# A change to a kernel

A Trainium2 kernel in raw Bass. Each change is traced through the code before it is run; then its result is given, and at the end why.

## The inputs

From the reference program:

~~~python
kernel_name = 'mk_conv_preact_d2_conv_nchw256_r2_41809a'
~~~

The reference program's inputs, by name, type and shape:

~~~text
x: float32 [16, 128, 32, 32]
L0_conv_g1: float32 [128]
L0_conv_w_qkv: float32 [384, 128]
L0_conv_mem_kv: float32 [2, 4, 32, 4]
L0_conv_w_out: float32 [128, 128]
L0_conv_b_out: float32 [128]
L0_conv_g2: float32 [128]
L1_conv_expert_weight: float32 [3, 128, 128, 3, 3]
L1_conv_rconv_w: float32 [16, 128]
L1_conv_rconv_b: float32 [16]
L1_conv_fc_w: float32 [384, 256]
L1_conv_fc_b: float32 [384]
~~~

## The kernel

This version passes the check below. Parts that the changes do not touch are left out, as marked.

~~~python
from contextlib import ExitStack
import concourse.bass as bass
from concourse import mybir
F32 = mybir.dt.float32
F32R = mybir.dt.float32r
ALU = mybir.AluOpType
ACT = mybir.ActivationFunctionType
AX = mybir.AxisListType
def attention_condconv_kernel(
    nc: bass.Bass,
    x: bass.AP,
    g1: bass.AP,
    w_qkv: bass.AP,
    mem_kv: bass.AP,
    w_out: bass.AP,
    b_out: bass.AP,
    g2: bass.AP,
    expert_weight: bass.AP,
    rconv_w: bass.AP,
    rconv_b: bass.AP,
    fc_w: bass.AP,
    fc_b: bass.AP,
    out: bass.AP,
):
    B, C, H, W = x.shape
    N = H * W
    NT = N // 128
    _, HEADS, DH, MEM = mem_kv.shape
    HID = HEADS * DH
    K, CO, _, KH, KW = expert_weight.shape
    TAPS = KH * KW
    RC = rconv_w.shape[0]
    SP = 4
    CELL = (H // SP) * (W // SP)
    RF = RC * SP * SP
    RCH = RF // 128
    GC = C // 32
    PH, PW = H + 2, W + 2
    HH = H // 2
    QKV = 3 * HID
    VEXT = HID + 2
    GN_EPS, NORM_MIN = 1e-5, 1e-12
# ... lines 43 to 46 left out
    with ctx:
        def sb(name, shape, dt=F32):
            return ctx.enter_context(nc.sbuf_tensor(name, shape, dt))
        def psum(name, shape):
            return ctx.enter_context(nc.psum_tensor(name, shape, F32))
        def sem(name):
            return ctx.enter_context(nc.semaphore(name))
# ... lines 54 to 78 left out
        rconv_bias = sb("rconv_bias", [128, RCH])
# ... lines 80 to 150 left out
        consts_loaded = sem("consts_loaded")
# ... lines 152 to 155 left out
        setup_dve = sem("setup_dve")
        setup_act = sem("setup_act")
        expert_tiles = sem("expert_tiles")
        experts_ready = sem("experts_ready")
# ... lines 160 to 180 left out
        ssq1_done = sem("ssq1_done")
        scale1_done = sem("scale1_done")
# ... lines 183 to 189 left out
        k_sub_done = sem("k_sub_done")
# ... lines 191 to 194 left out
        q_sub_done = sem("q_sub_done")
# ... lines 196 to 199 left out
        context_ps = sem("context_ps")
# ... lines 201 to 232 left out
        route_z_done = sem("route_z_done")
# ... lines 234 to 247 left out
        def tile(t):
            return slice(128 * t, 128 * t + 128)
        def half(h):
            return slice(512 * h, 512 * h + 512)
        def interior(pad, lo=0, hi=H):
            return pad[:, 1 + lo:1 + hi, 1:1 + W]
        def image(flat, lo=0, hi=H):
            return flat[:, lo * W:hi * W].rearrange("p (h w) -> p h w", w=W)
        def past(b, n):
            return not isinstance(b, int) or b >= n
        def slot_count(b, p):
            return 8 * (b - p) + 16
        FIRST, LAST = 4, B - 2
        def run_steps(eng, step):
            for t in range(FIRST):
                step(t, t % 2, True, t >= 1, t >= 2)
            with eng.Fori(FIRST, LAST - 1, 2) as i:
                step(i, 0, True, True, True)
                step(i + 1, 1, True, True, True)
            for t in range(LAST, B + 2):
                step(t, t % 2, t < B, t <= B, True)
        block = ctx.enter_context(nc.Block())
        @block.sync
        def _(sp):
            def load_xa(b, p):
                if past(b, 2):
                    sp.wait_ge(x1_done, b - 1)
                    sp.wait_ge(x1_hi_done, b - 1)
                    sp.wait_ge(x1_sq_done, b - 1)
                sp.dma_start(xa[p][:, :], x_d[b]).then_inc(xa_loaded[p], 16)
            def load_xb(b, p):
                if past(b, 2):
                    sp.wait_ge(x2_done, b - 1)
                sp.dma_start(xb[p][:, :], x_d[b]).then_inc(xb_loaded[p], 16)
            def store(b, p):
                sp.wait_ge(result_done, 2 * (b + 1))
                sp.dma_start(out_d[b], result[p][:, :]).then_inc(stored[p], 16)
            load_xa(0, 0)
            sp.dma_start(wqkv_raw[:, :, :], w_qkv.rearrange("(s o) c -> o s c", s=3)).then_inc(consts_loaded, 16)
            sp.dma_start(g1_c[:, :], g1.rearrange("(c a) -> c a", a=1)).then_inc(consts_loaded, 16)
            sp.dma_start(mem_c[:, :, :], mem_kv.rearrange("s h d m -> (h d) s m")).then_inc(consts_loaded, 16)
            sp.dma_start(wout_raw[:, :], w_out).then_inc(consts_loaded, 16)
            sp.dma_start(g2_c[:, :], g2.rearrange("(c a) -> c a", a=1)).then_inc(consts_loaded, 16)
            sp.dma_start(bias_raw[:, :], b_out.rearrange("(a c) -> a c", a=1).to_broadcast((128, C))).then_inc(consts_loaded, 16)
            sp.dma_start(rconv_raw[:, :], rconv_w).then_inc(consts_loaded, 16)
            for r in range(RC):
                rows = SP * SP
                at = (r % (RC // RCH)) * rows
                ch = r // (RC // RCH)
                sp.dma_start(rconv_bias[at:at + rows, ch:ch + 1],
                             rconv_b[r:r + 1].rearrange("(c a) -> c a", a=1).to_broadcast((rows, 1))).then_inc(consts_loaded, 16)
            sp.dma_start(fc_raw[:, :, :], fc_w.rearrange("(k c) j -> c k j", k=K)).then_inc(consts_loaded, 16)
            sp.dma_start(fc_bias[:, :], fc_b.rearrange("(k c) -> c k", k=K), allow_slow_non_contiguous=True).then_inc(consts_loaded, 16)
            load_xa(1, 1)
            sp.dma_start(expert_raw[:, :, :], expert_weight.rearrange("k o c i j -> o k (c i j)")).then_inc(experts_loaded, 16)
            def step(t, p, a, b, c):
                if b:
                    load_xb(t - 1, 1 - p)
                if a and not (isinstance(t, int) and t + 2 >= B):
                    load_xa(t + 2, p)
                if c:
                    store(t - 2, p)
            run_steps(sp, step)
            for p in range(2):
                sp.wait_ge(stored[p], 16 * (B // 2))
        CONSTS = 16 * (9 + RC)
        @block.gpsimd
        def _(pool):
            nc.gpsimd.memset(ident[:, :], 0.0)
            nc.gpsimd.memset(group_avg[:, :], 1.0 / GC)
            nc.gpsimd.memset(head_mask[:, :], float(DH) ** -0.5)
            nc.gpsimd.memset(memv_t[:, :], 1.0)
# ... lines 320 to 323 left out
            nc.gpsimd.memset(ones[:, :], 1.0).then_inc(pool_zeros, 1)
            pool.wait_ge(pool_zeros, 1)
            nc.gpsimd.affine_select(out=ident[:, :], in_=ident[:, :], compare_op=ALU.not_equal, fill=1.0,
                                    base=0, pattern=[[-1, 128]], channel_multiplier=1)
# ... lines 328 to 331 left out
            nc.gpsimd.memset(minus_half[:, :], -0.5).then_inc(pool_zeros, 1)
            pool.wait_ge(pool_zeros, 2)
            for mask, size in ((group_avg, GC), (head_mask, DH)):
                blocks = mask[:, :].rearrange("p (g j) -> p g j", j=size)
                last = nc.gpsimd.affine_select(out=blocks, in_=blocks, compare_op=ALU.is_ge, fill=0.0, base=size - 1,
                                               pattern=[[size, 128 // size], [0, size]], channel_multiplier=-1)
            last.then_inc(pool_consts, 1)
            def gn1(b, p):
                pool.wait_ge(gvar1_done, b + 1)
                if past(b, 2):
                    pool.wait_ge(x1_done, b - 1)
                    pool.wait_ge(x1_hi_done, b - 1)
                nc.gpsimd.tensor_tensor(rstd1[p][:, :], gvar1[:, :], minus_half[:, 0:1], ALU.pow).then_inc(rstd1_done, 1)
                pool.wait_ge(rstd1_done, b + 1)
                nc.gpsimd.tensor_tensor(shift1[p][:, :], nmean1[:, :], rstd1[p][:, :], ALU.mult).then_inc(shift1_done, 1)
            def normalise1(b, p):
                pool.wait_ge(xa_loaded[p], slot_count(b, p))
                if past(b, 1):
                    pool.wait_ge(x1_lo_done, b)
                pool.wait_ge(shift1_done, b + 1).then_inc(x1_started, 1)
                nc.gpsimd.tensor_scalar(x1[:, :], xa[p][:, :], rstd1[p][:, :], shift1[p][:, :], ALU.mult, ALU.add).then_inc(x1_done, 1)
# ... lines 353 to 357 left out
            def rms1(b, p):
                pool.wait_ge(ssq1_done, b + 1)
                if past(b, 1):
                    pool.wait_ge(qkv_done, NT * b)
                nc.gpsimd.tensor_tensor(scale1[:, :], ssq1[:, :], minus_half[:, :], ALU.pow).then_inc(scale1_done, 1)
            def q_normalise(b, p):
                pool.wait_ge(q_rsum_done, b + 1)
                nc.gpsimd.tensor_tensor(q_exp[:, :, :], q_exp[:, :, :],
                                        q_rsum[:, :].unsqueeze(2).to_broadcast((128, NT * HEADS, DH)),
                                        ALU.mult).then_inc(q_norm_done, 1)
            def rms2(b, p):
                pool.wait_ge(ssq2_done, b + 1)
                if past(b, 1):
                    pool.wait_ge(y_scaled_done, b)
                nc.gpsimd.tensor_tensor(scale2[:, :], ssq2[:, :], minus_half[:, :], ALU.pow).then_inc(scale2_done, 1)
            def gn2(b, p):
                pool.wait_ge(gvar2_done, b + 1)
                if past(b, 1):
                    pool.wait_ge(gate_n_done, b)
                nc.gpsimd.tensor_tensor(rstd2[:, :], gvar2[:, :], minus_half[:, 0:1], ALU.pow).then_inc(rstd2_done, 1)
            def pooled_products(b, p):
                pool.wait_ge(pooled_c_done, b + 1)
                pool.wait_ge(rstd2_done, b + 1)
                nc.gpsimd.tensor_tensor(pooled_n[:, :], pooled_c[:, :], rstd2[:, :].to_broadcast((128, SP * SP)), ALU.mult).then_inc(pooled_n_done, 1)
                pool.wait_ge(pooled_n_done, b + 1)
                if past(b, 1):
                    pool.wait_ge(route_y_ps, b)
                nc.gpsimd.tensor_tensor(route_prod[:, :, :],
                                        rconv_t[:, :].unsqueeze(2).to_broadcast((128, RC, SP * SP)),
                                        pooled_n[:, :].unsqueeze(1).to_broadcast((128, RC, SP * SP)),
                                        ALU.mult).then_inc(route_prod_done, 1)
            def filters_low(b, p):
                pool.wait_ge(w_full_done, b + 1)
                pool.wait_ge(w_hi_done, b + 1)
                if past(b, 2):
                    pool.wait_ge(conv_ps, 2 * (b - 1))
                nc.gpsimd.tensor_tensor(w_lo[p][:, :, :].rearrange("p t o -> p (t o)"), w_full[:, :],
                                        w_hi[p][:, :, :].bitcast(F32).rearrange("p t o -> p (t o)"),
                                        ALU.subtract).then_inc(w_lo_done, 1)
            pool.wait_ge(setup_dve, 1)
            gn1(0, 0)
            def step(t, p, a, b, c):
                if a:
                    normalise1(t, p)
                if b:
                    rms2(t - 1, 1 - p)
                if a:
                    rms1(t, p)
                if b:
                    gn2(t - 1, 1 - p)
                    pooled_products(t - 1, 1 - p)
                if a:
                    q_normalise(t, p)
                if b:
                    filters_low(t - 1, 1 - p)
                if a and not (isinstance(t, int) and t + 1 >= B):
                    gn1(t + 1, 1 - p)
            run_steps(pool, step)
        @block.scalar
        def _(act):
            act.wait_ge(pool_zeros, 1)
            nc.scalar.activation(ones_r[:, :], ones[:, :], ACT.Copy).then_inc(setup_act, 1)
            act.wait_ge(setup_dve, 1)
            nc.scalar.activation(wqkv_hi[:, :], wqkv_t[:, :], ACT.Copy).then_inc(setup_act, 1)
            def square_and_high1(b, p):
                act.wait_ge(shift1_done, b + 1)
                act.wait_ge(xa_loaded[p], slot_count(b, p))
                if past(b, 1):
                    act.wait_ge(ssq1_ps, b)
                nc.scalar.activation(x1_sq[:, :], xa[p][:, :], ACT.Square, bias=shift1[p][:, :], scale=rstd1[p][:, :]).then_inc(x1_sq_done, 1)
                if past(b, 1):
                    act.wait_ge(qkv_ps, NT * b)
                    act.wait_ge(x1_lo_done, b)
                nc.scalar.activation(x1_hi[:, :], xa[p][:, :], ACT.Identity, bias=shift1[p][:, :], scale=rstd1[p][:, :]).then_inc(x1_hi_done, 1)
            def qkv_evacuate(b, p):
                act.wait_ge(scale1_done, b + 1)
                if past(b, 1):
                    act.wait_ge(k_sub_done, b)
                    act.wait_ge(q_sub_done, b)
                    act.wait_ge(context_ps, b)
                for t in range(NT):
                    act.wait_ge(qkv_ps, NT * b + t + 1)
                    nc.scalar.activation(qkv[:, t, 0:QKV], ps_qkv[t % 2][:, 0:QKV], ACT.Copy, scale=scale1[:, t:t + 1]).then_inc(qkv_done, 1)
            def k_exponent(b, p):
                act.wait_ge(memk_sub_done, b + 1)
                nc.scalar.activation(memk_exp[:, :], memk_exp[:, :], ACT.Exp).then_inc(memk_exp_done, 1)
                act.wait_ge(k_sub_done, b + 1)
                nc.scalar.activation(k_exp[:, :, :], k_exp[:, :, :], ACT.Exp).then_inc(k_exp_done, 1)
            def q_exponent(b, p):
                act.wait_ge(q_sub_done, b + 1)
                nc.scalar.activation(q_exp[:, :, :], q_exp[:, :, :], ACT.Exp).then_inc(q_exp_done, 1)
            def context_evacuate(b, p):
                act.wait_ge(context_t_ps, b + 1)
                if past(b, 1):
                    act.wait_ge(mix_ps, b)
                nc.scalar.activation(context_t[:, :], ps_att[:, 0:HID], ACT.Copy).then_inc(context_t_done, 1)
            def q_evacuate(b, p):
                if past(b, 2):
                    act.wait_ge(y_ps, b - 1)
                for h in range(2):
                    act.wait_ge(q_t_ps, 2 * b + h + 1)
                    nc.scalar.activation(q_t[p][:, half(h)], ps_qkv[h][:, :], ACT.Copy).then_inc(q_t_done, 1)
            def square2(b, p):
                act.wait_ge(y_ps, b + 1)
                if past(b, 1):
                    act.wait_ge(ssq2_sum_done, b)
                nc.scalar.activation(y_sq[:, :], ps_y[:, :], ACT.Square).then_inc(y_sq_done, 1)
            def image_high(b, p):
                act.wait_ge(nmean2_done, b + 1)
                if past(b, 2):
                    act.wait_ge(conv_ps, 2 * (b - 1))
                nc.scalar.activation(interior(pad_hi[p]), image(x2[p]), ACT.Identity, bias=nmean2[:, :]).then_inc(pad_hi_done, 1)
            def gate_exponent(b, p):
                act.wait_ge(route_zr_done, b + 1)
                nc.scalar.activation(route_e[:, :], route_zr[:, :], ACT.Exp, scale=-1.0).then_inc(route_e_done, 1)
            def filters_first(b, p):
                act.wait_ge(gate_n_done, b + 1)
                if past(b, 1):
                    act.wait_ge(w_second_done, b)
                nc.scalar.activation(w_first[:, :], experts[:, 0, :], ACT.Copy, scale=gate_n[:, 0:1]).then_inc(w_first_done, 1)
            def filters_high(b, p):
                act.wait_ge(w_full_done, b + 1)
                if past(b, 2):
                    act.wait_ge(conv_ps, 2 * (b - 1))
                nc.scalar.activation(w_hi[p][:, :, :].rearrange("p t o -> p (t o)"), w_full[:, :], ACT.Copy).then_inc(w_hi_done, 1)
            def experts_evacuate():
                n = 0
                for k in range(K):
                    for first in range(0, TAPS, 4):
                        taps = min(4, TAPS - first)
                        act.wait_ge(expert_tiles, n + 1)
                        last = nc.scalar.activation(experts[:, k, first * CO:(first + taps) * CO],
                                                    ps_conv[n % 2][:, 0:taps * CO], ACT.Copy).then_inc(experts_ready, 1)
                        n += 1
            def step(t, p, a, b, c):
                if a:
                    square_and_high1(t, p)
                if b:
                    square2(t - 1, 1 - p)
                if a:
                    qkv_evacuate(t, p)
                if b:
                    image_high(t - 1, 1 - p)
                if a:
                    k_exponent(t, p)
                    q_exponent(t, p)
                if b:
                    gate_exponent(t - 1, 1 - p)
                    filters_first(t - 1, 1 - p)
                if a:
                    context_evacuate(t, p)
                if b:
                    filters_high(t - 1, 1 - p)
                if a:
                    q_evacuate(t, p)
                if isinstance(t, int) and t == 0:
                    experts_evacuate()
            run_steps(act, step)
        EXPERT_FILLS = K * -(-TAPS // 4)
        @block.vector
        def _(dve):
            v = nc.vector
            dve.wait_ge(consts_loaded, CONSTS)
            dve.wait_ge(setup_pe, 1)
            v.tensor_scalar(wqkv_t[:, :], ps_y[:, 0:QKV], g1_c[:, :], None, ALU.mult)
            v.tensor_copy(rconv_t[:, :], ps_y[:, 512:512 + RC]).then_inc(setup_dve, 1)
            dve.wait_ge(setup_act, 2)
            v.tensor_tensor(wqkv_lo[:, :], wqkv_t[:, :], wqkv_hi[:, :].bitcast(F32), ALU.subtract).then_inc(setup_dve, 1)
            dve.wait_ge(setup_pe, 2)
            v.tensor_copy(wout_t[:, :], ps_att[:, 0:C])
            v.tensor_copy(memk_t[:, :], ps_att[0:MEM, 128:256])
            v.tensor_copy(memv_t[:, 0:HID], ps_att[0:MEM, 256:384])
            v.tensor_scalar(bias_share[:, :], bias_raw[:, :], 1.0 / HEADS, None, ALU.mult)
            v.tensor_reduce(memk_max[:, :], mem_c[:, 0, :], AX.X, ALU.max).then_inc(setup_dve, 1)
            dve.wait_ge(setup_dve, 3)
            v.tensor_scalar(memk_diag[:, :], ident[:, :], memk_max[:, :], None, ALU.mult).then_inc(setup_dve, 1)
            for ch in range(RCH):
                dve.wait_ge(setup_pe, 3 + ch)
                v.tensor_copy(fc_t[:, ch, :], ps_y[:, 512 * ch:512 * ch + K * C]).then_inc(setup_dve, 1)
            dve.wait_ge(setup_dve, 4 + RCH)
            def gn1_stats(b, p):
                dve.wait_ge(xa_loaded[p], slot_count(b, p))
                if past(b, 1):
                    dve.wait_ge(meanvar1_done, b)
                for h in range(2):
                    last = v.bn_stats(stats1[:, h, :], xa[p][:, half(h)])
                last.then_inc(stats1_done, 1)
                if past(b, 1):
                    dve.wait_ge(gmean1_ps, b)
                    dve.wait_ge(spread1_done, b)
                dve.wait_ge(stats1_done, b + 1).then_inc(stats1_read, 1)
                v.bn_aggr(meanvar1[:, :], stats1[:, :, :].rearrange("p h s -> p (h s)")).then_inc(meanvar1_done, 1)
            def gn1_spread(b, p):
                dve.wait_ge(gmean1_ps, b + 1)
                if past(b, 1):
                    dve.wait_ge(shift1_done, b)
                v.tensor_scalar(nmean1[:, :], ps_stat[:, 0:1], -1.0, None, ALU.mult).then_inc(nmean1_done, 1)
                dve.wait_ge(nmean1_done, b + 1)
                v.tensor_tensor(dev1[:, :], meanvar1[:, 0:1], nmean1[:, :], ALU.add).then_inc(dev1_done, 1)
                dve.wait_ge(dev1_done, b + 1)
                if past(b, 1):
                    dve.wait_ge(gvar1_ps, b)
                v.scalar_tensor_tensor(spread1[:, :], dev1[:, :], dev1[:, :], meanvar1[:, 1:2], ALU.mult, ALU.add).then_inc(spread1_done, 1)
            def gn1_var(b, p):
                dve.wait_ge(gvar1_ps, b + 1)
                if past(b, 1):
                    dve.wait_ge(rstd1_done, b)
                v.tensor_scalar(gvar1[:, :], ps_stat[:, 0:1], GN_EPS, None, ALU.add).then_inc(gvar1_done, 1)
            def rms1(b, p):
                dve.wait_ge(ssq1_ps, b + 1)
                if past(b, 1):
                    dve.wait_ge(scale1_done, b)
                v.tensor_scalar(ssq1[:, :], ps_stat[:, 0:NT], 1.0 / C, NORM_MIN ** 2 / C, ALU.mult, ALU.max).then_inc(ssq1_done, 1)
            def k_partial_max(b, p):
                dve.wait_ge(qkv_done, NT * (b + 1))
                if past(b, 1):
                    dve.wait_ge(k_part_ps, b)
                v.tensor_reduce(k_max_part[:, :], qkv[:, :, HID:2 * HID].rearrange("p t c -> p c t"), AX.X, ALU.max).then_inc(k_part_done, 1)
            def k_maximum(b, p):
                dve.wait_ge(k_part_ps, b + 1)
                if past(b, 1):
                    dve.wait_ge(k_diag_done, b)
                v.tensor_reduce(k_max[:, :], ps_att[:, 0:128], AX.X, ALU.max).then_inc(k_max_done, 1)
                dve.wait_ge(k_max_done, b + 1)
                if past(b, 1):
                    dve.wait_ge(k_shift_ps, b)
                v.scalar_tensor_tensor(k_diag[:, :], ident[:, :], k_max[:, :], memk_diag[:, :], ALU.mult, ALU.max).then_inc(k_diag_done, 1)
            def k_subtract(b, p):
                dve.wait_ge(k_shift_ps, b + 1)
                if past(b, 1):
                    dve.wait_ge(context_ps, b)
                v.tensor_tensor(memk_exp[:, :], memk_t[:, :], ps_att[0:MEM, 0:HID], ALU.subtract).then_inc(memk_sub_done, 1)
                v.tensor_tensor(k_exp[:, :, :], qkv[:, :, HID:2 * HID],
                                ps_att[:, 0:HID].unsqueeze(1).to_broadcast((128, NT, HID)), ALU.subtract).then_inc(k_sub_done, 1)
# ... lines 592 to 602 left out
            def q_sums(b, p):
                dve.wait_ge(q_exp_done, b + 1)
                if past(b, 1):
                    dve.wait_ge(q_rsum_done, b)
                v.tensor_reduce(q_sum[:, :], q_exp[:, :, :], AX.X, ALU.add).then_inc(q_sum_done, 1)
                dve.wait_ge(q_sum_done, b + 1)
                if past(b, 1):
                    dve.wait_ge(q_norm_done, b)
                v.reciprocal(q_rsum[:, :], q_sum[:, :]).then_inc(q_rsum_done, 1)
# ... lines 612 to 620 left out
            def mix_evacuate(b, p):
                dve.wait_ge(mix_ps, b + 1)
                if past(b, 2):
                    dve.wait_ge(y_ps, b - 1)
                v.tensor_tensor(mix[p][:, :], ps_att[:, 0:C], bias_share[:, :], ALU.add).then_inc(mix_done, 1)
# ... lines 626 to 634 left out
            def y_scale(b, p):
                dve.wait_ge(scale2_done, b + 1)
                if past(b, 1):
                    dve.wait_ge(y_t_ps, b)
                v.tensor_tensor(y_scaled[:, :, :], ps_y[:, :].rearrange("p (t c) -> p t c", c=C),
                                scale2[:, :].unsqueeze(2).to_broadcast((128, NT, C)), ALU.mult).then_inc(y_scaled_done, 1)
            def residual1(b, p):
                dve.wait_ge(y_t_ps, b + 1)
                dve.wait_ge(xb_loaded[p], slot_count(b, p))
                if past(b, 2):
                    dve.wait_ge(result_done, 2 * (b - 1))
                v.scalar_tensor_tensor(x2[p][:, :], ps_y[:, :], g2_c[:, :], xb[p][:, :], ALU.mult, ALU.add).then_inc(x2_done, 1)
# ... lines 647 to 677 left out
            def gn2_var(b, p):
                dve.wait_ge(gvar2_ps, b + 1)
                if past(b, 1):
                    dve.wait_ge(rstd2_done, b)
                v.tensor_scalar(gvar2[:, :], ps_stat[:, 0:1], GN_EPS, None, ALU.add).then_inc(gvar2_done, 1)
            def image_low(b, p):
                dve.wait_ge(nmean2_done, b + 1)
                dve.wait_ge(pad_hi_done, b + 1)
                if past(b, 2):
                    dve.wait_ge(conv_ps, 2 * (b - 1))
                v.scalar_tensor_tensor(interior(pad_lo[p]), image(x2[p]), nmean2[:, :],
                                       interior(pad_hi[p]).bitcast(F32), ALU.add, ALU.subtract).then_inc(pad_lo_done, 1)
            def route_first(b, p):
                dve.wait_ge(route_y_ps, b + 1)
                if past(b, 1):
                    dve.wait_ge(route_z_ps, b)
                for ch in range(RCH):
                    last = v.tensor_scalar(route_y[:, ch:ch + 1], ps_stat[:, ch:ch + 1], rconv_bias[:, ch:ch + 1], 0.0, ALU.add, ALU.max)
                last.then_inc(route_y_done, 1)
            def route_second(b, p):
                dve.wait_ge(route_z_ps, b + 1)
                if past(b, 1):
                    dve.wait_ge(route_zr_done, b)
                v.tensor_tensor(route_z[:, :], ps_stat[:, 0:K], fc_bias[:, :], ALU.add).then_inc(route_z_done, 1)
                dve.wait_ge(route_z_done, b + 1)
                if past(b, 1):
                    dve.wait_ge(route_e_done, b)
                v.tensor_scalar(route_zr[:, :], route_z[:, :], 0.0, None, ALU.max).then_inc(route_zr_done, 1)
            def gates(b, p):
                dve.wait_ge(route_e_done, b + 1)
                if past(b, 1):
# ... lines 709 to 719 left out
                v.tensor_scalar(gate_n[:, :], gate[:, :], rstd2[:, :], None, ALU.mult).then_inc(gate_n_done, 1)
            def filters(b, p):
                dve.wait_ge(gate_n_done, b + 1)
                dve.wait_ge(w_first_done, b + 1)
# ... lines 724 to 730 left out
                v.scalar_tensor_tensor(w_full[:, :], experts[:, 2, :], gate_n[:, 2:3], w_second[:, :], ALU.mult, ALU.add).then_inc(w_full_done, 1)
            def residual2(b, p, h):
                dve.wait_ge(conv_ps, 2 * b + h + 1)
                if past(b, 2):
                    dve.wait_ge(stored[p], slot_count(b - 2, p))
                v.tensor_tensor(result[p][:, half(h)], ps_conv[h][:, :], x2[p][:, half(h)], ALU.add).then_inc(result_done, 1)
            def step(t, p, a, b, c):
                if b:
                    rms2_sum(t - 1, 1 - p)
                if a:
                    rms1(t, p)
                if b:
                    y_scale(t - 1, 1 - p)
                    residual1(t - 1, 1 - p)
                    gn2_stats(t - 1, 1 - p)
                    gn2_spread(t - 1, 1 - p)
                if a:
                    k_partial_max(t, p)
                if b:
                    gn2_var(t - 1, 1 - p)
                if a:
                    k_maximum(t, p)
                    q_subtract(t, p)
                    k_subtract(t, p)
                if b:
                    route_first(t - 1, 1 - p)
                    image_low(t - 1, 1 - p)
                    route_second(t - 1, 1 - p)
                if c:
                    residual2(t - 2, p, 0)
                if a:
                    q_sums(t, p)
                if b:
                    gates(t - 1, 1 - p)
                if a:
                    context_scale(t, p)
                if b:
                    if isinstance(t, int) and t == 1:
                        dve.wait_ge(experts_ready, EXPERT_FILLS)
                    filters(t - 1, 1 - p)
                if a:
                    mix_evacuate(t, p)
                    if not (isinstance(t, int) and t + 1 >= B):
                        gn1_stats(t + 1, 1 - p)
                        gn1_spread(t + 1, 1 - p)
                        gn1_var(t + 1, 1 - p)
                if c:
                    residual2(t - 2, p, 1)
            gn1_stats(0, 0)
            gn1_spread(0, 0)
            gn1_var(0, 0)
            run_steps(dve, step)
        @block.tensor
        def _(pe):
            mm = nc.tensor.matmul
            tr = nc.tensor.transpose
            pe.wait_ge(pool_consts, 1)
            pe.wait_ge(consts_loaded, CONSTS)
            for s in range(3):
                tr(ps_y[:, tile(s)], wqkv_raw[:, s, :], ident[:, :])
            tr(ps_y[:, 512:512 + RC], rconv_raw[:, :], ident[0:RC, 0:RC]).then_inc(setup_pe, 1)
            tr(ps_att[:, 0:C], wout_raw[:, :], ident[:, :])
            tr(ps_att[0:MEM, 128:256], mem_c[:, 0, :], ident[:, :])
            tr(ps_att[0:MEM, 256:384], mem_c[:, 1, :], ident[:, :]).then_inc(setup_pe, 1)
            pe.wait_ge(setup_dve, 2)
            for ch in range(RCH):
                for k in range(K):
                    last = tr(ps_y[:, 512 * ch + 128 * k:512 * ch + 128 * k + 128], fc_raw[:, k, tile(ch)], ident[:, :])
                last.then_inc(setup_pe, 1)
            pe.wait_ge(setup_dve, 4)
            def expert_transposes():
                pe.wait_ge(experts_loaded, 16)
                n = 0
                for k in range(K):
                    by_tap = expert_raw[:, k, :].rearrange("o (c t) -> o t c", t=TAPS)
                    for first in range(0, TAPS, 4):
                        if n >= 2:
                            pe.wait_ge(experts_ready, n - 1)
                        for tap in range(first, min(first + 4, TAPS)):
                            last = tr(ps_conv[n % 2][:, tile(tap - first)], by_tap[:, tap, :], ident[:, :])
                        last.then_inc(expert_tiles, 1)
                        n += 1
            def gn1_mean(b, p):
                pe.wait_ge(meanvar1_done, b + 1)
                if past(b, 1):
                    pe.wait_ge(ssq1_done, b)
                if past(b, 2):
                    pe.wait_ge(route_z_done, b - 1)
                mm(ps_stat[:, 0:1], group_avg[:, :], meanvar1[:, 0:1], start=True, stop=True).then_inc(gmean1_ps, 1)
            def gn1_var(b, p):
                pe.wait_ge(spread1_done, b + 1)
                mm(ps_stat[:, 0:1], group_avg[:, :], spread1[:, :], start=True, stop=True).then_inc(gvar1_ps, 1)
            def squares1(b, p):
                pe.wait_ge(x1_sq_done, b + 1)
                pe.wait_ge(gvar1_done, b + 1)
                for t in range(NT):
                    last = mm(ps_stat[:, t:t + 1], x1_sq[:, tile(t)], ones[:, 0:1], start=True, stop=True)
                last.then_inc(ssq1_ps, 1)
            def project(b, p, t):
                if t == 0:
                    pe.wait_ge(x1_lo_done, b + 1)
# ... lines 832 to 837 left out
                mm(o, x1_hi[:, tile(t)], wqkv_lo[:, :], start=False, stop=False)
                mm(o, x1_lo[:, tile(t)], wqkv_hi[:, :], start=False, stop=True).then_inc(qkv_ps, 1)
            def k_part_transpose(b, p):
                pe.wait_ge(k_part_done, b + 1)
                if past(b, 1):
                    pe.wait_ge(mix_done, b)
                tr(ps_att[:, 0:128], k_max_part[:, :], ident[:, :]).then_inc(k_part_ps, 1)
            def k_shift(b, p):
                pe.wait_ge(k_diag_done, b + 1)
                mm(ps_att[:, 0:HID], ones_r[:, :], k_diag[:, :], start=True, stop=True).then_inc(k_shift_ps, 1)
            def contexts(b, p):
                pe.wait_ge(memk_exp_done, b + 1)
                pe.wait_ge(k_exp_done, b + 1)
                mm(ps_att[:, 0:VEXT], memk_exp[:, :], memv_t[:, :], start=True, stop=False)
                for t in range(NT):
                    last = mm(ps_att[:, 0:VEXT], k_exp[:, t, :], qkv[:, t, 2 * HID:3 * HID + 2], start=False, stop=(t == NT - 1))
                last.then_inc(context_ps, 1)
            def context_transpose(b, p):
                pe.wait_ge(context_done, b + 1)
                tr(ps_att[:, 0:HID], context[:, :], ident[:, :]).then_inc(context_t_ps, 1)
            def mixes(b, p):
                pe.wait_ge(context_t_done, b + 1)
                mm(ps_att[:, 0:C], context_t[:, :], wout_t[:, :], start=True, stop=True).then_inc(mix_ps, 1)
            def q_transpose(b, p):
                pe.wait_ge(q_norm_done, b + 1)
                pe.wait_ge(qkv_done, NT * (b + 1))
                for h in range(2):
                    for t in range(NT // 2):
                        tt = NT // 2 * h + t
                        last = tr(ps_qkv[h][:, tile(t)], q_exp[:, HEADS * tt:HEADS * (tt + 1), :].rearrange("p h d -> p (h d)"), ident[:, :])
                    last.then_inc(q_t_ps, 1)
            def outputs(b, p):
                pe.wait_ge(mix_done, b + 1)
                pe.wait_ge(q_t_done, 2 * (b + 1))
                if past(b, 1):
                    pe.wait_ge(x2_done, b)
                for t in range(NT):
                    last = mm(ps_y[:, tile(t)], q_t[p][:, tile(t)], mix[p][:, :], start=True, stop=True)
                last.then_inc(y_ps, 1)
            def y_transpose(b, p):
                pe.wait_ge(y_scaled_done, b + 1)
                for t in range(NT):
                    last = tr(ps_y[:, tile(t)], y_scaled[:, t, :], ident[:, :])
                last.then_inc(y_t_ps, 1)
            def gn2_mean(b, p):
                pe.wait_ge(meanvar2_done, b + 1)
                if past(b, 1):
                    pe.wait_ge(route_z_done, b)
                if not (isinstance(b, int) and b == B - 1):
                    pe.wait_ge(ssq1_done, b + 2)
                mm(ps_stat[:, 0:1], group_avg[:, :], meanvar2[:, 0:1], start=True, stop=True).then_inc(gmean2_ps, 1)
            def gn2_var(b, p):
                pe.wait_ge(spread2_done, b + 1)
                mm(ps_stat[:, 0:1], group_avg[:, :], spread2[:, :], start=True, stop=True).then_inc(gvar2_ps, 1)
            def route_first(b, p):
                pe.wait_ge(route_prod_done, b + 1)
                pe.wait_ge(gvar2_done, b + 1)
                flat = route_prod[:, :, :].rearrange("p r s -> p (r s)")
                for ch in range(RCH):
                    last = mm(ps_stat[:, ch:ch + 1], flat[:, tile(ch)], ones[:, 0:1], start=True, stop=True)
                last.then_inc(route_y_ps, 1)
            def route_second(b, p):
                pe.wait_ge(route_y_done, b + 1)
                for k in range(K):
                    for ch in range(RCH):
                        last = mm(ps_stat[:, k:k + 1], fc_t[:, ch, k * C:(k + 1) * C], route_y[:, ch:ch + 1],
                                  start=(ch == 0), stop=(ch == RCH - 1))
                last.then_inc(route_z_ps, 1)
            def convolution(b, p):
                pe.wait_ge(w_lo_done, b + 1)
                pe.wait_ge(pad_lo_done, b + 1)
                pe.wait_ge(pad_hi_done, b + 1)
                for h in range(2):
                    if past(b, 1):
                        pe.wait_ge(result_done, 2 * (b - 1) + h + 1)
                    n = 0
                    for tap in range(TAPS):
                        di, dj = tap // KW, tap % KW
                        rows, cols = slice(HH * h + di, HH * h + di + HH), slice(dj, dj + W)
                        for weight, pixels in ((w_hi[p], pad_hi[p]), (w_hi[p], pad_lo[p]), (w_lo[p], pad_hi[p])):
                            last = mm(ps_conv[h][:, :], weight[:, tap, :], pixels[:, rows, cols],
                                      start=(n == 0), stop=(n == 3 * TAPS - 1))
                            n += 1
                            if n == 3 * TAPS:
                                last.then_inc(conv_ps, 1)
                            yield
            def step(t, p, a, b, c):
                products = convolution(t - 2, p) if c else iter(())
                def conv(n):
                    for _ in range(n):
                        next(products, None)
                if b:
                    outputs(t - 1, 1 - p)
                conv(4)
                if a:
                    squares1(t, p)
                conv(6)
                if b:
                    y_transpose(t - 1, 1 - p)
                for tt in range(NT):
                    if a:
                        project(t, p, tt)
                    conv(1)
                if b:
                    gn2_mean(t - 1, 1 - p)
                conv(2)
                if b:
                    gn2_var(t - 1, 1 - p)
                conv(2)
                if a:
                    k_part_transpose(t, p)
                    conv(2)
                    k_shift(t, p)
                conv(5)
                if b:
                    route_first(t - 1, 1 - p)
                conv(3)
                if b:
                    route_second(t - 1, 1 - p)
                if a:
                    contexts(t, p)
                    conv(3)
                    context_transpose(t, p)
                    conv(3)
                    mixes(t, p)
                    conv(2)
                    q_transpose(t, p)
                conv(6)
                if a and not (isinstance(t, int) and t + 1 >= B):
                    gn1_mean(t + 1, 1 - p)
                    conv(3)
                    gn1_var(t + 1, 1 - p)
                conv(54)
                if isinstance(t, int) and t == 0:
                    expert_transposes()
            gn1_mean(0, 0)
            gn1_var(0, 0)
            run_steps(pe, step)
_INS = ['x', 'L0_conv_g1', 'L0_conv_w_qkv', 'L0_conv_mem_kv', 'L0_conv_w_out', 'L0_conv_b_out', 'L0_conv_g2',
        'L1_conv_expert_weight', 'L1_conv_rconv_w', 'L1_conv_rconv_b', 'L1_conv_fc_w', 'L1_conv_fc_b']
def kernel(**inputs):
    import numpy as _np
    import concourse.bacc as _bacc
# ... lines 981 to 983 left out
    arrays, args = {}, []
    for name in _INS:
        a = _np.ascontiguousarray(inputs[name])
        arrays[f"in_{name}_dram"] = a
        args.append(nc.dram_tensor(f"in_{name}_dram", a.shape, _mybir.dt.from_np(a.dtype), kind="ExternalInput").ap())
    shape = inputs["x"].shape
    args.append(nc.dram_tensor("out_0_dram", shape, _mybir.dt.float32, kind="ExternalOutput").ap())
# ... lines 991 to 994 left out
~~~

## The check

Each version is built for the chip and then run in the instruction-level simulator with its race detector on. The run must end, and the outputs must be finite and agree with the reference within bounds. A version can fail by a data race, a semaphore race, a deadlock, NaN or inf, wrong values, a read of memory that it has not written, or a refusal by the build. The simulator fills memory that was never written with NaN and refuses most reads of bytes that still belong to an earlier tile.

## Change 1, to the kernel above

~~~diff
--- before.py
+++ after.py
@@ -257,15 +257,21 @@
             return not isinstance(b, int) or b >= n
         def slot_count(b, p):
             return 8 * (b - p) + 16
-        FIRST, LAST = 4, B - 2
+        OLDEST = 3
+        STEPS = B + OLDEST
+        FIRST, LAST = OLDEST + 2, B - 1
         def run_steps(eng, step):
             for t in range(FIRST):
-                step(t, t % 2, True, t >= 1, t >= 2)
+                step(t, t % 2)
             with eng.Fori(FIRST, LAST - 1, 2) as i:
-                step(i, 0, True, True, True)
-                step(i + 1, 1, True, True, True)
-            for t in range(LAST, B + 2):
-                step(t, t % 2, t < B, t <= B, True)
+                step(i, FIRST % 2)
+                step(i + 1, 1 - FIRST % 2)
+            for t in range(LAST, STEPS):
+                step(t, t % 2)
+        def do(part, t, p, age, *args):
+            b = t - age
+            if not isinstance(b, int) or 0 <= b < B:
+                part(b, (p - age) % 2, *args)
         block = ctx.enter_context(nc.Block())
         @block.sync
         def _(sp):
@@ -290,27 +296,21 @@
             sp.dma_start(g2_c[:, :], g2.rearrange("(c a) -> c a", a=1)).then_inc(consts_loaded, 16)
             sp.dma_start(bias_raw[:, :], b_out.rearrange("(a c) -> a c", a=1).to_broadcast((128, C))).then_inc(consts_loaded, 16)
             sp.dma_start(rconv_raw[:, :], rconv_w).then_inc(consts_loaded, 16)
-            for r in range(RC):
-                rows = SP * SP
-                at = (r % (RC // RCH)) * rows
-                ch = r // (RC // RCH)
-                sp.dma_start(rconv_bias[at:at + rows, ch:ch + 1],
-                             rconv_b[r:r + 1].rearrange("(c a) -> c a", a=1).to_broadcast((rows, 1))).then_inc(consts_loaded, 16)
+            for ch in range(RCH):
+                filters = rconv_b[ch * (RC // RCH):(ch + 1) * (RC // RCH)]
+                sp.dma_start(rconv_bias[:, ch:ch + 1],
+                             filters.rearrange("(r s a) -> r s a", s=1, a=1).to_broadcast((RC // RCH, SP * SP, 1))).then_inc(consts_loaded, 16)
             sp.dma_start(fc_raw[:, :, :], fc_w.rearrange("(k c) j -> c k j", k=K)).then_inc(consts_loaded, 16)
             sp.dma_start(fc_bias[:, :], fc_b.rearrange("(k c) -> c k", k=K), allow_slow_non_contiguous=True).then_inc(consts_loaded, 16)
-            load_xa(1, 1)
             sp.dma_start(expert_raw[:, :, :], expert_weight.rearrange("k o c i j -> o k (c i j)")).then_inc(experts_loaded, 16)
-            def step(t, p, a, b, c):
-                if b:
-                    load_xb(t - 1, 1 - p)
-                if a and not (isinstance(t, int) and t + 2 >= B):
-                    load_xa(t + 2, p)
-                if c:
-                    store(t - 2, p)
+            def step(t, p):
+                do(load_xa, t, p, -1)
+                do(load_xb, t, p, 1)
+                do(store, t, p, 3)
             run_steps(sp, step)
             for p in range(2):
                 sp.wait_ge(stored[p], 16 * (B // 2))
-        CONSTS = 16 * (9 + RC)
+        CONSTS = 16 * (9 + RCH)
         @block.gpsimd
         def _(pool):
             nc.gpsimd.memset(ident[:, :], 0.0)
@@ -394,24 +394,17 @@
                 nc.gpsimd.tensor_tensor(w_lo[p][:, :, :].rearrange("p t o -> p (t o)"), w_full[:, :],
                                         w_hi[p][:, :, :].bitcast(F32).rearrange("p t o -> p (t o)"),
                                         ALU.subtract).then_inc(w_lo_done, 1)
-            pool.wait_ge(setup_dve, 1)
-            gn1(0, 0)
-            def step(t, p, a, b, c):
-                if a:
-                    normalise1(t, p)
-                if b:
-                    rms2(t - 1, 1 - p)
-                if a:
-                    rms1(t, p)
-                if b:
-                    gn2(t - 1, 1 - p)
-                    pooled_products(t - 1, 1 - p)
-                if a:
-                    q_normalise(t, p)
-                if b:
-                    filters_low(t - 1, 1 - p)
-                if a and not (isinstance(t, int) and t + 1 >= B):
-                    gn1(t + 1, 1 - p)
+            def step(t, p):
+                do(gn1, t, p, 0)
+                do(normalise1, t, p, 0)
+                do(q_normalise, t, p, 1)
+                do(gn2, t, p, 2)
+                if isinstance(t, int) and t == 2:
+                    pool.wait_ge(setup_dve, 1)
+                do(pooled_products, t, p, 2)
+                do(rms1, t, p, 0)
+                do(rms2, t, p, 1)
+                do(filters_low, t, p, 2)
             run_steps(pool, step)
         @block.scalar
         def _(act):
@@ -429,13 +422,14 @@
                     act.wait_ge(qkv_ps, NT * b)
                     act.wait_ge(x1_lo_done, b)
                 nc.scalar.activation(x1_hi[:, :], xa[p][:, :], ACT.Identity, bias=shift1[p][:, :], scale=rstd1[p][:, :]).then_inc(x1_hi_done, 1)
-            def qkv_evacuate(b, p):
-                act.wait_ge(scale1_done, b + 1)
-                if past(b, 1):
-                    act.wait_ge(k_sub_done, b)
-                    act.wait_ge(q_sub_done, b)
-                    act.wait_ge(context_ps, b)
-                for t in range(NT):
+            def qkv_evacuate(b, p, tiles):
+                if tiles[0] == 0:
+                    act.wait_ge(scale1_done, b + 1)
+                    if past(b, 1):
+                        act.wait_ge(k_sub_done, b)
+                        act.wait_ge(q_sub_done, b)
+                        act.wait_ge(context_ps, b)
+                for t in tiles:
                     act.wait_ge(qkv_ps, NT * b + t + 1)
                     nc.scalar.activation(qkv[:, t, 0:QKV], ps_qkv[t % 2][:, 0:QKV], ACT.Copy, scale=scale1[:, t:t + 1]).then_inc(qkv_done, 1)
             def k_exponent(b, p):
@@ -489,29 +483,22 @@
                         last = nc.scalar.activation(experts[:, k, first * CO:(first + taps) * CO],
                                                     ps_conv[n % 2][:, 0:taps * CO], ACT.Copy).then_inc(experts_ready, 1)
                         n += 1
-            def step(t, p, a, b, c):
-                if a:
-                    square_and_high1(t, p)
-                if b:
-                    square2(t - 1, 1 - p)
-                if a:
-                    qkv_evacuate(t, p)
-                if b:
-                    image_high(t - 1, 1 - p)
-                if a:
-                    k_exponent(t, p)
-                    q_exponent(t, p)
-                if b:
-                    gate_exponent(t - 1, 1 - p)
-                    filters_first(t - 1, 1 - p)
-                if a:
-                    context_evacuate(t, p)
-                if b:
-                    filters_high(t - 1, 1 - p)
-                if a:
-                    q_evacuate(t, p)
-                if isinstance(t, int) and t == 0:
+            def step(t, p):
+                do(k_exponent, t, p, 1)
+                do(q_exponent, t, p, 1)
+                do(square_and_high1, t, p, 0)
+                do(image_high, t, p, 2)
+                do(context_evacuate, t, p, 1)
+                do(q_evacuate, t, p, 1)
+                do(gate_exponent, t, p, 2)
+                if isinstance(t, int) and t == 1:
                     experts_evacuate()
+                do(qkv_evacuate, t, p, 0, range(0, 1))
+                do(square2, t, p, 1)
+                do(qkv_evacuate, t, p, 0, range(1, 4))
+                do(filters_first, t, p, 2)
+                do(qkv_evacuate, t, p, 0, range(4, 8))
+                do(filters_high, t, p, 2)
             run_steps(act, step)
         EXPERT_FILLS = K * -(-TAPS // 4)
         @block.vector
@@ -734,51 +721,33 @@
                 if past(b, 2):
                     dve.wait_ge(stored[p], slot_count(b - 2, p))
                 v.tensor_tensor(result[p][:, half(h)], ps_conv[h][:, :], x2[p][:, half(h)], ALU.add).then_inc(result_done, 1)
-            def step(t, p, a, b, c):
-                if b:
-                    rms2_sum(t - 1, 1 - p)
-                if a:
-                    rms1(t, p)
-                if b:
-                    y_scale(t - 1, 1 - p)
-                    residual1(t - 1, 1 - p)
-                    gn2_stats(t - 1, 1 - p)
-                    gn2_spread(t - 1, 1 - p)
-                if a:
-                    k_partial_max(t, p)
-                if b:
-                    gn2_var(t - 1, 1 - p)
-                if a:
-                    k_maximum(t, p)
-                    q_subtract(t, p)
-                    k_subtract(t, p)
-                if b:
-                    route_first(t - 1, 1 - p)
-                    image_low(t - 1, 1 - p)
-                    route_second(t - 1, 1 - p)
-                if c:
-                    residual2(t - 2, p, 0)
-                if a:
-                    q_sums(t, p)
-                if b:
-                    gates(t - 1, 1 - p)
-                if a:
-                    context_scale(t, p)
-                if b:
-                    if isinstance(t, int) and t == 1:
-                        dve.wait_ge(experts_ready, EXPERT_FILLS)
-                    filters(t - 1, 1 - p)
-                if a:
-                    mix_evacuate(t, p)
-                    if not (isinstance(t, int) and t + 1 >= B):
-                        gn1_stats(t + 1, 1 - p)
-                        gn1_spread(t + 1, 1 - p)
-                        gn1_var(t + 1, 1 - p)
-                if c:
-                    residual2(t - 2, p, 1)
-            gn1_stats(0, 0)
-            gn1_spread(0, 0)
-            gn1_var(0, 0)
+            def step(t, p):
+                do(gn1_stats, t, p, 0)
+                do(k_subtract, t, p, 1)
+                do(gn1_spread, t, p, 0)
+                do(residual1, t, p, 2)
+                do(gn1_var, t, p, 0)
+                do(gn2_stats, t, p, 2)
+                do(q_sums, t, p, 1)
+                do(rms1, t, p, 0)
+                do(gn2_spread, t, p, 2)
+                do(residual2, t, p, 3, 0)
+                do(gn2_var, t, p, 2)
+                do(image_low, t, p, 2)
+                do(context_scale, t, p, 1)
+                do(mix_evacuate, t, p, 1)
+                do(route_first, t, p, 2)
+                do(route_second, t, p, 2)
+                do(rms2_sum, t, p, 1)
+                do(gates, t, p, 2)
+                if isinstance(t, int) and t == 2:
+                    dve.wait_ge(experts_ready, EXPERT_FILLS)
+                do(filters, t, p, 2)
+                do(k_partial_max, t, p, 0)
+                do(k_maximum, t, p, 0)
+                do(y_scale, t, p, 1)
+                do(q_subtract, t, p, 0)
+                do(residual2, t, p, 3, 1)
             run_steps(dve, step)
         @block.tensor
         def _(pe):
@@ -812,10 +781,10 @@
                         n += 1
             def gn1_mean(b, p):
                 pe.wait_ge(meanvar1_done, b + 1)
-                if past(b, 1):
+                if past(b, 3):
+                    pe.wait_ge(route_z_done, b - 2)
+                elif past(b, 1):
                     pe.wait_ge(ssq1_done, b)
-                if past(b, 2):
-                    pe.wait_ge(route_z_done, b - 1)
                 mm(ps_stat[:, 0:1], group_avg[:, :], meanvar1[:, 0:1], start=True, stop=True).then_inc(gmean1_ps, 1)
             def gn1_var(b, p):
                 pe.wait_ge(spread1_done, b + 1)
@@ -881,10 +850,10 @@
                 last.then_inc(y_t_ps, 1)
             def gn2_mean(b, p):
                 pe.wait_ge(meanvar2_done, b + 1)
-                if past(b, 1):
+                if not (isinstance(b, int) and b + 2 >= B):
+                    pe.wait_ge(ssq1_done, b + 3)
+                else:
                     pe.wait_ge(route_z_done, b)
-                if not (isinstance(b, int) and b == B - 1):
-                    pe.wait_ge(ssq1_done, b + 2)
                 mm(ps_stat[:, 0:1], group_avg[:, :], meanvar2[:, 0:1], start=True, stop=True).then_inc(gmean2_ps, 1)
             def gn2_var(b, p):
                 pe.wait_ge(spread2_done, b + 1)
@@ -921,57 +890,43 @@
                             if n == 3 * TAPS:
                                 last.then_inc(conv_ps, 1)
                             yield
-            def step(t, p, a, b, c):
-                products = convolution(t - 2, p) if c else iter(())
+            def step(t, p):
+                convolving = not isinstance(t, int) or t >= OLDEST
+                products = convolution(t - OLDEST, (p - OLDEST) % 2) if convolving else iter(())
                 def conv(n):
                     for _ in range(n):
                         next(products, None)
-                if b:
-                    outputs(t - 1, 1 - p)
+                do(y_transpose, t, p, 2)
+                conv(5)
+                do(gn1_mean, t, p, 0)
+                conv(5)
+                do(gn1_var, t, p, 0)
                 conv(4)
-                if a:
-                    squares1(t, p)
+                do(contexts, t, p, 1)
+                conv(4)
+                do(squares1, t, p, 0)
+                do(gn2_mean, t, p, 2)
+                conv(3)
+                do(gn2_var, t, p, 2)
+                conv(3)
+                do(context_transpose, t, p, 1)
+                conv(3)
+                do(mixes, t, p, 1)
+                do(q_transpose, t, p, 1)
+                do(route_first, t, p, 2)
+                conv(5)
+                do(outputs, t, p, 1)
+                do(route_second, t, p, 2)
+                if isinstance(t, int) and t == 1:
+                    expert_transposes()
+                for tt in range(NT):
+                    do(project, t, p, 0, tt)
+                    conv(1)
                 conv(6)
-                if b:
-                    y_transpose(t - 1, 1 - p)
-                for tt in range(NT):
-                    if a:
-                        project(t, p, tt)
-                    conv(1)
-                if b:
-                    gn2_mean(t - 1, 1 - p)
-                conv(2)
-                if b:
-                    gn2_var(t - 1, 1 - p)
-                conv(2)
-                if a:
-                    k_part_transpose(t, p)
-                    conv(2)
-                    k_shift(t, p)
-                conv(5)
-                if b:
-                    route_first(t - 1, 1 - p)
-                conv(3)
-                if b:
-                    route_second(t - 1, 1 - p)
-                if a:
-                    contexts(t, p)
-                    conv(3)
-                    context_transpose(t, p)
-                    conv(3)
-                    mixes(t, p)
-                    conv(2)
-                    q_transpose(t, p)
-                conv(6)
-                if a and not (isinstance(t, int) and t + 1 >= B):
-                    gn1_mean(t + 1, 1 - p)
-                    conv(3)
-                    gn1_var(t + 1, 1 - p)
+                do(k_part_transpose, t, p, 0)
+                conv(4)
+                do(k_shift, t, p, 0)
                 conv(54)
-                if isinstance(t, int) and t == 0:
-                    expert_transposes()
-            gn1_mean(0, 0)
-            gn1_var(0, 0)
             run_steps(pe, step)
 _INS = ['x', 'L0_conv_g1', 'L0_conv_w_qkv', 'L0_conv_mem_kv', 'L0_conv_w_out', 'L0_conv_b_out', 'L0_conv_g2',
         'L1_conv_expert_weight', 'L1_conv_rconv_w', 'L1_conv_rconv_b', 'L1_conv_fc_w', 'L1_conv_fc_b']
~~~

### Trace

**Step 1. Hunks in order.**
- `run_steps`, `do`: OLDEST = 3, FIRST = 5, LAST = B-1, STEPS = B+3. Parts take an age, and parity becomes `(p - age) % 2`.
- sync: per-filter `rconv_bias` loads become RCH DMAs. `load_xa` runs at age -1, `load_xb` at 1, `store` at 3. CONSTS becomes 16*(9+RCH).
- gpsimd: `gn1` moves into step t. The `setup_dve` wait moves to t = 2. Attention parts run at ages 0 and 1, `gn2` and the filter parts at 2.
- scalar: `qkv_evacuate` takes tile ranges. Expert evacuation moves to t = 1. Parts are reordered.
- vector: new order; `k_subtract` at age 1, `residual1` at 2, `residual2` at 3.
- tensor: `gn1_mean` and `gn2_mean` waits on `ps_stat` change. A new order interleaves convolution of t-3 with the other parts.

**Step 2. Loop bounds.** The final `stored` wait of `16 * (B // 2)` per parity implies B even. `Fori(5, B-2, 2)` gives i = 5, 7, ..., B-3, and i+1 ends at B-2. The tail covers B-1 to B+2. Inside the loop the smallest b is 5-3 = 2 and the largest is (B-2)+1 = B-1, from `load_xa`. Both are valid batches, so every symbolic `past(b, 2)` is true. With p = 1 at i = 5, `(1 - 3) % 2` is 0, the parity of batch 2. The bounds close.

**Step 3. Constant loads.** The remaining `consts_loaded` DMAs are wqkv, g1, mem, wout, g2, bias, rconv_raw, fc_raw and fc_bias: nine, plus RCH. CONSTS agrees. RC//RCH is 128/16 = 8, so source (8, 16, 1) has 128 elements, and element r*16+s lands on partition r*16+s, as before. The destination view is (128, 1). The DMA page of the Trainium skill treats each side's access pattern separately in choosing engines, but does not say whether the builder demands equal shapes. This remains a small doubt.

**Step 4. Does `ps_stat` get overwritten before it is read?** PE's order in step t is `gn1_mean(t)`, `gn1_var(t)`, `squares1(t)`, `gn2_mean(t-2)`, `gn2_var(t-2)`, then the two routes of t-2.
- At t = 3, `gn1_mean` waits `route_z_done` >= 1: batch 0, routed in step 2.
- At t = 1 and 2, the earlier use is the squares, and `ssq1_done, b` covers it.
- `gn2_mean(t-2)` waits `ssq1_done, b + 3`, which is t+1 and covers `squares1(t)`.
- For b = B-2, no squares remain. `route_z_done, b` covers batch B-3.

Those waits order the reuse.

**Step 5. `ps_y`, `ps_att` and `qkv` with longer lives.**
- `outputs(t-1)` waits `x2_done` >= t-1, so `residual1(t-2)` has read `ps_y`.
- `k_part_transpose(t)` waits `mix_done` >= t, so the previous attention batch has left `ps_att`.
- `qkv_evacuate(t)` starts at tile 0 behind `k_sub_done`, `q_sub_done` and `context_ps`, all >= t. The later ranges follow on the same ScalarE queue, so the wait need not be repeated.

No early overwrite appears. Part of `project` and all of `q_subtract` and `context_scale` are left out, so their own waits cannot be checked here.

**Step 6. Start of the pipeline.** gpsimd's `setup_dve` wait at t = 2 stands before `pooled_products(0)`, the first printed gpsimd read of `rconv_t`. Expert transposes and evacuations meet in step 1: PE issues them before `project(1)`, ScalarE before `qkv_evacuate(1)`. VectorE asks for `EXPERT_FILLS` in step 2. No convolution runs until t = 3, so `ps_conv` is free. Steps 0 to 2 show no blocking cycle.

**Step 7. Do PE and VectorE agree about half 0 of the convolution?** `residual2(b, p, 0)` waits `conv_ps, 2 * b + 1`. Only `if n == 3 * TAPS: last.then_inc(conv_ps, 1)` raises that semaphore. Two halves fit `conv(54)`, so with TAPS = 9 one half is 27 products. Each `next` issues exactly one product before `yield`.

PE's count in step t >= 3:
- `conv(5)` after `y_transpose`: 5
- `conv(5)` after `gn1_mean`: 10
- `conv(4)` after `gn1_var`: 14
- `conv(4)` after `contexts`: 18
- `conv(3)` after `gn2_mean`: 21
- `conv(3)` after `gn2_var`: 24
- then `do(context_transpose, t, p, 1)`
- only afterwards `conv(3)`: 27

So 24 products are issued when PE reaches `context_transpose(t-1)`, three short of the increment.

**Step 8. What does that transpose need?** It opens with `pe.wait_ge(context_done, b + 1)`. At t = 3, b = 2 and the value is 3. `context` is produced by VectorE's `context_scale`, whose body is left out; its place between `contexts` and `context_transpose` is fixed by name, and no printed part increments `context_done`. Steps 1 and 2 scale batches 0 and 1, giving 2. The third comes from `context_scale(2)` in step 3.

VectorE's order in step 3 is `gn2_spread(1)`, `residual2(0, ., 0)`, `gn2_var(1)`, `image_low(1)`, `context_scale(2)`. The residual waits `conv_ps` >= 1, the 27th product. The scale stands behind it in the same instruction stream, and a blocked `dve.wait_ge` holds everything after it.

PE waits for `context_done` = 3 before issuing products 25 to 27. VectorE waits for product 27 before running `context_scale(2)`. This is a closed cycle.

**Step 9. Can anything open the cycle?** PE's one reordering, per the Trainium skill's TensorE page, pulls LDWEIGHTS ahead; matmuls stay in program order. Products 25 to 27 cannot pass the transpose. The three products also follow an explicit semaphore wait in PE's stream. VectorE's queue is strict FIFO by the same page. No other engine increments `conv_ps` in the printed code, and `ps_conv` half 0 was never the obstacle at t = 3, since `past(0, 1)` is false.

Comparison with the old order: 4+6+8+2+2+2+5+3 = 32 products preceded `contexts`, so half 0 was finished before `context_transpose`. The new order lost that margin by three products.

**Step 10. Other waits in step 3.** `gn2_var(1)` on PE needs `spread2_done`, which VectorE issues before the residual, so PE does reach the transpose. `squares1(3)` needs `gvar1_done`, from `gn1_var(3)` on VectorE, after `residual1(1)`, whose `y_t_ps` comes from PE's first instructions. `ssq1_done` = 4 follows `q_sums(2)`, also before the residual. Both engines therefore arrive at the blocking pair.

**Step 11. Weighing.** The circular wait is certain on every schedule from step 3, the first step that convolves. The builder's view of the (8, 16, 1) source against (128, 1) is the only earlier doubt, and no printed rule refuses it. No race is visible in steps 0 to 2. The forecast is a deadlock between PE at `context_transpose(2)` and VectorE at `residual2(0, ., 0)`.

Verdict before the run: it deadlocks (chance of passing: 3 in 100).

### Result

The version deadlocked.

~~~text
DeadlockException: Deadlock detected!
simulate(): machine quiescent with 18 timeline(s) still parked — deadlock:
  Core 0: DVE waits for PE, PE waits for DVE.
  The program has branches, so an instruction said to be still to come may never run.
  Core 0: DVE is stuck at I-1274 (TensorTensor, kernel.py:723): conv_ps (Sem198) is 0 and must be >= 1. PE I-2461 (Matmult, kernel.py:887) would add 1, but comes 3 instructions after I-2458, where PE is stuck; 15 more instructions would add to it.
  Core 0: PE is stuck at I-2458 (Matmult, kernel.py:826): context_done (Sem154) is 2 and must be >= 3. DVE I-1286 (TensorScalarPtr, kernel.py:607) would add 1, but comes 8 instructions after I-1274, where DVE is stuck; 5 more instructions would add to it.
  Core 0: PL is stuck at I-270 (EventSemaphore, just before kernel.py:377): gvar2_done (Sem177) is 1 and must be >= 2. DVE I-1277 (TensorScalarPtr, k
~~~

## Trying a fix

Steps 7 and 8 found this: DVE I-1274 lacks `conv_ps` 1, which PE I-2461 adds three instructions after stuck I-2458, lacking `context_done` 3. The cut PL line follows from DVE. PE must issue 27 products before `context_transpose`; moving its later `conv(3)` keeps VectorE's order.

~~~diff
--- before.py
+++ after.py
@@ -910,6 +910,6 @@
                 do(gn2_var, t, p, 2)
                 conv(3)
+                conv(3)
                 do(context_transpose, t, p, 1)
-                conv(3)
                 do(mixes, t, p, 1)
                 do(q_transpose, t, p, 1)
~~~

Product 27 now precedes the `context_done` wait, and PE's earlier waits depend only on VectorE work before `residual2(b, p, 0)`. Product 28 still comes after `mixes`, so half 1 keeps its place and the total stays 54. The same order serves every step to B. The remaining risk is a race in left-out waits from step 3 on, which the deadlock may have hidden. Chance of passing: 86 in 100.

The patched version passed the check.

The pass confirms that the cycle is gone, with no race reported in the left-out waits, though the patched version was not run on a chip. The patch cures the fault. It gives up three products between `context_transpose` and `mixes`. "PE must issue 27 products" is too strong: `residual2` half 0 could stand after `context_scale`. "depend only on VectorE work" is false: ScalarE raises `k_exp_done`. It does so after VectorE's `k_subtract`, which stands before the residual, so the order still holds.

## Why change 1 failed

The deciding rule is that an engine's blocked wait holds everything behind it. It comes from the code's waits and the Trainium skill's in-order matmuls and strict VectorE queue. Before the change PE issued 29 products ahead of its `route_first`, and the residual stood after VectorE's `route_second`, so the increment never depended on anything behind the residual. A chip would likely hang too (not run).

The trace in hindsight. Steps 7 and 8 decided it, and both hold. Step 8 placed the increment of `context_done` in `context_scale` by name, its body being left out; the message puts it on DVE behind the residual, as assumed. Step 7's TAPS = 9 is borne out by the distance of three instructions. Step 3's doubt about the (8, 16, 1) source is settled for this builder: the failing version reached simulation, and the patched version keeps that DMA. Step 5 left `project` and `q_subtract` unchecked; the pass reports no race there, under the simulator only.

To carry over. When interleaved matmuls of one batch share PE's stream with waits for another batch, count the products issued before each PE wait, and check that no instruction that the wait depends on, on any engine, stands behind a wait for a later product.
